# A change to a kernel

A Trainium2 kernel in raw Bass. Each change is traced through the code before it is run; then its result is given, and at the end why.

## The inputs

From the reference program:

~~~python
kernel_name = 'mk_seq_postln_d1_jaxref_r8_7190a7'
_drawn_inputs = setup_inputs
def setup_inputs(seed: int=0):
    np.random.seed(seed)
    _w = jnp.asarray
    def _L0_attn_setup():
        import jax, jax.numpy as jnp
        import numpy as np
        B, T, C, H = (2, 256, 128, 16)
        R = 32
        LORA_SCALE = 0.5
        HD = C // H
        def lora_linear(x, w, b, la, lb):
            return x @ w.T + b + LORA_SCALE * (x @ la.T @ lb.T)
        key = jax.random.key(seed)
        ks = jax.random.split(key, 8)
        std = 0.02
        return {'x': jax.random.normal(ks[0], (B, T, C), jnp.float32), 'w_attn': jax.random.normal(ks[1], (3 * C, C), jnp.float32) * std, 'b_attn': jnp.zeros((3 * C,), jnp.float32), 'la_attn': jax.random.normal(ks[2], (R, C), jnp.float32) * std, 'lb_attn': jax.random.normal(ks[3], (3 * C, R), jnp.float32) * std, 'w_proj': jax.random.normal(ks[4], (C, C), jnp.float32) * std, 'b_proj': jnp.zeros((C,), jnp.float32), 'la_proj': jax.random.normal(ks[5], (R, C), jnp.float32) * std, 'lb_proj': jax.random.normal(ks[6], (C, R), jnp.float32) * std}
    _L0_attn_in = _L0_attn_setup()
    def _L0_ffn_setup():
        import jax, jax.numpy as jnp
        import numpy as np
        NUM_EXPERTS = 8
        TOP_K = 2
        B, T, D, F = (4, 256, 128, 352)
        key = jax.random.key(seed)
        ks = jax.random.split(key, 5)
        return {'x': jax.random.normal(ks[0], (B, T, D), dtype=jnp.float32), 'router_w': jax.random.normal(ks[1], (D, NUM_EXPERTS), dtype=jnp.float32) * 0.02, 'gate_proj': jax.random.normal(ks[2], (NUM_EXPERTS, D, F), dtype=jnp.float32) * 0.02, 'up_proj': jax.random.normal(ks[3], (NUM_EXPERTS, D, F), dtype=jnp.float32) * 0.02, 'down_proj': jax.random.normal(ks[4], (NUM_EXPERTS, F, D), dtype=jnp.float32) * 0.02}
    _L0_ffn_in = _L0_ffn_setup()
    _d = {'L0_attn_x': _L0_attn_in['x'], 'L0_attn_w_attn': _L0_attn_in['w_attn'], 'L0_attn_b_attn': _L0_attn_in['b_attn'], 'L0_attn_la_attn': _L0_attn_in['la_attn'], 'L0_attn_lb_attn': _L0_attn_in['lb_attn'], 'L0_attn_w_proj': _L0_attn_in['w_proj'], 'L0_attn_b_proj': _L0_attn_in['b_proj'], 'L0_attn_la_proj': _L0_attn_in['la_proj'], 'L0_attn_lb_proj': _L0_attn_in['lb_proj'], 'L0_ffn_router_w': _L0_ffn_in['router_w'], 'L0_ffn_gate_proj': _L0_ffn_in['gate_proj'], 'L0_ffn_up_proj': _L0_ffn_in['up_proj'], 'L0_ffn_down_proj': _L0_ffn_in['down_proj']}
    _x0 = _d['L0_attn_x']
    _d['L0_attn_x'] = jax.random.normal(jax.random.fold_in(jax.random.key(seed), 1), (4, 512, 128), dtype=_x0.dtype)
    del _x0
    return _d
def setup_inputs(seed=0):
    import zlib
    import numpy as np
    out = dict(_drawn_inputs(seed))
    spreads = {'L0_attn_b_attn': (0.0, 0.398), 'L0_attn_b_proj': (0.0, 0.1)}
    factors = {'L0_attn_w_attn': 8.0,
     'L0_attn_la_attn': 8.0,
     'L0_attn_lb_attn': 8.0,
     'L0_attn_la_proj': 8.0,
     'L0_attn_lb_proj': 8.0,
     'L0_ffn_router_w': 8.0,
     'L0_ffn_gate_proj': 8.0,
     'L0_ffn_up_proj': 8.0,
     'L0_ffn_down_proj': 8.0}
    for name, (base, spread) in spreads.items():
        noise = np.random.default_rng([zlib.crc32(name.encode()), seed]).standard_normal(out[name].shape)
        drawn = base * np.exp(spread * noise) if base else spread * noise
        out[name] = jnp.asarray(drawn.astype(out[name].dtype))
    for name, factor in factors.items():
        out[name] = (out[name] * factor).astype(out[name].dtype)
    return out
~~~

## The kernel

This version passes the check below. Parts that the changes do not touch are left out, as marked.

~~~python
from contextlib import ExitStack
import concourse.bass as bass
from concourse import mybir
ALU = mybir.AluOpType
ACT = mybir.ActivationFunctionType
F32 = mybir.dt.float32
BF16 = mybir.dt.bfloat16
I32 = mybir.dt.int32
U32 = mybir.dt.uint32
AX_X = mybir.AxisListType.X
P = 128
def causal_attention_then_top2_experts(
    nc: bass.Bass,
    x: bass.AP, w_attn: bass.AP, b_attn: bass.AP, la_attn: bass.AP, lb_attn: bass.AP,
    w_proj: bass.AP, b_proj: bass.AP, la_proj: bass.AP, lb_proj: bass.AP,
    router_w: bass.AP, gate_proj: bass.AP, up_proj: bass.AP, down_proj: bass.AP,
    out: bass.AP, parts_scratch: bass.AP, rows_scratch: bass.AP, chosen_scratch: bass.AP,
):
    B, T, C = x.shape
    H = 16
    D = C // H
    LORA_R = la_attn.shape[0]
    LORA_SCALE = 0.5
    SCALE = float(D) ** -0.5
    EPS = 1e-5
    NEG = -3.0e38
    E = router_w.shape[1]
    F = gate_proj.shape[2]
    TOKENS = B * T
    NT = TOKENS // P
    TB = T // P
    HQ = 4
    QPB = H // HQ
    G = B * QPB
    PARTS = 3
    PRODUCTS = 6
    ROWS = D * PRODUCTS
    ALL_ROWS = ROWS + PARTS
    Q_SLOTS = ((0, 3, 0), (3, 2, 1), (5, 1, 2))
    K_SLOTS = ((0, 3, None), (3, 2, None), (5, 1, None))
    HALF = P // 2
    FC = [(c, min(P, F - c)) for c in range(0, F, P)]
    NFC = len(FC)
    REGION = TOKENS + 2 * P
    MAX_TILES = TOKENS // P
    ET = (2 * TOKENS + E * (P - 1)) // P
    ROW = C + 2
    NO_ROW = 1 << 20
    ONE_ONE = 0x3F803F80
    RING = 8
    OUT_RING = 4
    POOL_ADDS = (1, 2, 3)
# ... lines 53 to 56 left out
    with ExitStack() as ctx:
        def sb(name, shape, dt=F32):
            return ctx.enter_context(nc.sbuf_tensor(name, shape, dt))
        def pb(name, shape, dt=F32):
            return ctx.enter_context(nc.psum_tensor(name, shape, dt))
        def sem(name):
            return ctx.enter_context(nc.semaphore(name))
        X = sb("X", [P, NT, C])
        WA = sb("WA", [P, 3, C])
        WP = sb("WP", [P, C])
        LB = sb("LB", [P, 4, LORA_R])
        LA = sb("LA", [LORA_R, 2, C])
        lbT = sb("lbT", [LORA_R, 4, P])
        WT = sb("WT", [P, 3, C])
        WPT = sb("WPT", [P, C])
        RW = sb("RW", [P, E])
# ... lines 73 to 75 left out
        identf = sb("identf", [P, P])
        identb = sb("identb", [P, P], BF16)
        before = sb("before", [P, P], BF16)
# ... lines 79 to 83 left out
        PW = [(TB - kb) * P for kb in range(TB)]
        POFF = [HQ * sum(PW[:kb]) for kb in range(TB)]
# ... lines 86 to 91 left out
        EARLY = 8 * T
# ... lines 93 to 95 left out
        early_taken = [0]
        def reuse(*shape):
            n = 1
            for extent in shape:
                n *= extent
            flat = early[:, early_taken[0]:early_taken[0] + n]
            early_taken[0] += n
            assert early_taken[0] <= EARLY
            names = "abcd"[:len(shape)]
            return flat.rearrange(f"p ({' '.join(names)}) -> p {' '.join(names)}",
                                  **{name: extent for name, extent in zip(names[1:], shape[1:])})
# ... lines 107 to 112 left out
        MAX_ROWS = HQ * PARTS * TB
# ... lines 114 to 116 left out
        Y = reuse(TB, C)
        yT = reuse(T)
        XR = reuse(TB, C)
# ... lines 120 to 124 left out
        mv = sb("mv", [P, TB, 2])
        veps = sb("veps", [P, TB])
        shift1 = sb("shift1", [P, TB])
        rstd = sb("rstd", [P, TB])
        minus_half = sb("minus_half", [P, TB])
        x1T = reuse(T)
        rows = reuse(2, TB, ROW)
        numbers = sb("numbers", [P, 2, NT], I32)
        lanes = sb("lanes", [P, TB, E])
        sc = sb("sc", [P, TB, E])
        top = sb("top", [P, TB, 8])
        topi = sb("topi", [P, TB, 8], U32)
        topf = sb("topf", [P, 2, TB])
        hot = sb("hot", [P, 2, TB, E])
        hots = sb("hots", [P, TB, E], BF16)
        hot_sum = sb("hot_sum", [P, E], BF16)
        carry = sb("carry", [P, E], BF16)
        ranks = sb("ranks", [P, 2, TB, E])
        rank = sb("rank", [P, 2, TB])
        place = sb("place", [P, 2, TB], U32)
        gap = sb("gap", [P, TB])
        egap = sb("egap", [P, TB])
        steps16 = sb("steps16", [P, E, MAX_TILES])
        over = reuse(E, MAX_TILES)
        count = sb("count", [P, E])
        ntiles = sb("ntiles", [P, E])
# ... lines 151 to 165 left out
        GUW = sb("GUW", [P, E, 2, F])
        DW = sb("DW", [P, E, NFC, C])
        taken = [0]
        def take(n):
            taken[0] += n
            return free_p[:, taken[0] - n:taken[0]]
# ... lines 172 to 180 left out
        misc = pb("misc", [P, T])
# ... lines 182 to 203 left out
        fT_full, fT_out, proj_full = sem("fT_full"), sem("fT_out"), sem("proj_full")
        dchain = sem("dchain")
        stats_ready, veps_ready, rstd_ready = sem("stats_ready"), sem("veps_ready"), sem("rstd_ready")
        x1_ready, x1T_full, x1T_out = sem("x1_ready"), sem("x1T_full"), sem("x1T_out")
        router_full, scores_copied, hot_ready, gap_ready, egap_ready = sem("router_full"), sem("scores_copied"), sem("hot_ready"), sem("gap_ready"), sem("egap_ready")
        shift1_ready, residual_done, prefix_read = sem("shift1_ready"), sem("residual_done"), sem("prefix_read")
        prefix_full, place_ready, numbered, scattered = sem("prefix_full"), sem("place_ready"), sem("numbered"), sem("scattered")
        fills_ready, tables_ready, filled = sem("fills_ready"), sem("tables_ready"), sem("filled")
        experts_loaded = sem("experts_loaded")
        xg_loaded = [sem(f"xg_loaded{i}") for i in range(RING)]
        xgT_full, xgT_ready = sem("xgT_full"), sem("xgT_ready")
        gate_full, gu_full, silu_done, h_ready = sem("gate_full"), sem("gu_full"), sem("silu_done"), sem("h_ready")
        hT_full, hT_ready, y_full, ys_ready = sem("hT_full"), sem("hT_ready"), sem("y_full"), sem("ys_ready")
# ... lines 217 to 219 left out
        S_UNITS = [(3, 0, 2), (3, 2, 2), (2, 0, 2), (2, 2, 2), (1, 0, 4), (0, 0, 4)]
        T_UNITS = [(0, 0, 2), (0, 2, 2), (1, 0, 2), (1, 2, 2), (2, 0, 4), (3, 0, 4)]
        NU = len(S_UNITS)
        MASKED_FROM = G - 2
        def q_slot(g, u):
            return u % 3 if g < 2 else (0, 2, 1, 2, 1, 2)[u]
        def k_slot(g, u):
            return (1, 0, 0, 2, 0, 1)[u] if g < G - 2 else u % 3
        def s_view(u, n):
            qb, _, heads = S_UNITS[u]
            return slot[n][:, :].rearrange("p (a c k) -> p a c k", a=2, k=[128, 256, 512, 512][qb])[:, :, 0:heads // 2, 0:(qb + 1) * P]
        def t_view(u, n):
            kb, _, heads = T_UNITS[u]
            return slot[n][:, :].rearrange("p (a c k) -> p a c k", a=2, k=[512, 512, 256, 128][kb])[:, :, 0:heads // 2, 0:PW[kb]]
        def p_view(par, kb):
            return Pt[:, par, POFF[kb]:POFF[kb] + HQ * PW[kb]].rearrange("p (h q) -> p h q", h=HQ)
        def number_column(j):
            return rows[:, j, :, C:C + 1].rearrange("p t a -> p (t a)").bitcast(I32)
        W_DMAS = 3
        LATE_DMAS = 4
        STACK_DMAS = 2 * 2 * 16
        LOOP_FROM = 8
        LOOP_ENDS = LOOP_FROM + (ET - 1 - LOOP_FROM) // RING * RING
        def expert_steps(eng, step):
            for s in range(LOOP_FROM):
                step(s, s % RING)
            with eng.Fori(0, (LOOP_ENDS - LOOP_FROM) // RING) as i:
                for r in range(RING):
                    step(RING * i + (LOOP_FROM + r), (LOOP_FROM + r) % RING)
            for s in range(LOOP_ENDS, ET + 2):
                step(s, s % RING)
        block = ctx.enter_context(nc.Block())
        @block.sync
        def _(sp):
# ... lines 254 to 261 left out
            def store_parts(b):
                for s, split, slots in ((0, qsplit, Q_SLOTS), (1, ksplit, K_SLOTS)):
                    sp.wait_ge(split, b + 1)
                    dst = parts_scratch[b, s].rearrange("(p e) t -> p e t", e=PRODUCTS)
                    for first, n, part in slots:
                        src = parts[b][:, s, 0:n, :] if part is None else parts[b][:, s, part:part + 1, :].broadcast_to([P, n, T])
                        sp.dma_start(dst[:, first:first + n, :], src).then_inc(parts_stored[s][b], 16)
            def load_stacks(b):
                if b:
                    sp.wait_ge(stacks_loaded, STACK_DMAS * b)
                for s in range(2):
                    sp.wait_ge(parts_stored[s][b], 16 * PARTS)
                    src = parts_scratch[b, s].rearrange("(j a r) t -> a r j t", a=2, r=D * PRODUCTS)
                    for a in range(2):
                        stack = (Qs, Ks)[s][HALF * a:HALF * a + ROWS, QPB * b:QPB * (b + 1)].rearrange("p g c t -> p (g c) t")
                        sp.dma_start(stack, src[a]).then_inc(stacks_loaded, 16)
            def store_maxrows(g):
                sp.wait_ge(mT_copied, g + 1)
                for a in range(2):
                    row = HALF * a + ROWS
                    n = MAX_ROWS // 2
                    sp.dma_start(Qs[row:row + PARTS, g].rearrange("e c (t q) -> e (c t) q", q=P),
                                 mT[n * a:n * (a + 1), g % 2, :]).then_inc(maxrows[g % 2], 16)
            def load_expert(e):
                for w, src in enumerate((gate_proj, up_proj)):
                    sp.dma_start(GUW[:, e, w, :], src[e]).then_inc(experts_loaded, 16)
                full = F // P
                sp.dma_start(DW[:, e, 0:full, :], down_proj[e, 0:full * P, :].rearrange("(k p) c -> p k c", p=P)).then_inc(experts_loaded, 16)
                sp.dma_start(DW[0:F - full * P, e, full, :], down_proj[e, full * P:F, :]).then_inc(experts_loaded, 16)
# ... lines 291 to 317 left out
            def first_row(j):
                return sp.value_load(row_of[0:1, bass.ds(j, 1)], min_val=0, max_val=E * REGION - P)
            def load_rows(j, ring, at=None):
                if at is None:
                    at = first_row(j)
                sp.dma_start(xg[:, ring, :], rows_scratch[bass.ds(at, P), :]).then_inc(xg_loaded[ring], 16)
            first_rows = [first_row(j) for j in range(4)]
            sp.wait_ge(scattered, 16 + 2 * TB * B * 16)
            sp.wait_ge(filled, 16 * E)
            sp.wait_ge(pv_done, G)
            for j in range(RING):
                load_rows(j, j, first_rows[j] if j < len(first_rows) else None)
            with sp.Fori(1, ET // RING) as i:
                for r in range(RING):
# ... lines 332 to 343 left out
                if b == B - 1:
                    sp.wait_ge(last_half, 1)
                sp.dma_start(out_tiles[:, b * TB:(b + 1) * TB, :], X[:, b * TB:(b + 1) * TB, :]).then_inc(out_stored, 16)
            sp.wait_ge(out_stored, 16 * B)
        @block.gpsimd
        def _(pool):
            pool.dma_start(RW[:, :], router_w).then_inc(scattered, 16)
            pool.memset(identf[:, :], 0.0).then_inc(ident0, 1)
            pool.memset(pick[:, :], 0.0).then_inc(ident0, 1)
            pool.memset(tri[:, :], 0.0).then_inc(ident0, 1)
            pool.wait_ge(ident0, 3)
            pool.affine_select(out=identf[:, :], in_=identf[:, :], compare_op=ALU.not_equal, fill=1.0,
                               base=0, pattern=[[-1, P]], channel_multiplier=1).then_inc(ident_ready, 1)
# ... lines 357 to 365 left out
            pool.wait_ge(ident_ready, 1)
            pool.tensor_copy(identb[:, :], identf[:, :]).then_inc(consts_ready, 1)
            pool.memset(tri_after[:, :], 0.0).then_inc(ident0, 1)
            pool.wait_ge(ident0, 5)
            upper = tri_after[0:HALF, :]
            pool.affine_select(out=upper, in_=upper, compare_op=ALU.is_ge, fill=NEG,
                               base=-HALF, pattern=[[1, P]], channel_multiplier=-1).then_inc(mask_ready, 1)
            pool.memset(ones_rows[:, :].bitcast(I32), ONE_ONE).then_inc(ones_ready, 1)
            pool.wait_ge(mask_ready, 2)
            for mask in (tri, tri_after):
# ... lines 376 to 396 left out
            pool.wait_ge(ident0, 8)
            pool.memset(fill[:, :, C:C + 1].bitcast(I32), NO_ROW).then_inc(lists_ready, 1)
            pool.wait_ge(xT_full, B)
            pool.wait_ge(late_loaded, 16 * LATE_DMAS)
# ... lines 401 to 403 left out
            def split_max(g):
                pool.wait_ge(max_done, NU * g + NU)
                if g >= 2:
                    pool.wait_ge(mT_full, g - 1)
                m = negm[:, g % 2]
                r = mrest[:, g % 2]
                p = [mparts[:, g % 2, :, e] for e in range(PARTS)]
                pool.tensor_copy(p[0], m).then_inc(mchain, 1)
                pool.wait_ge(mchain, 3 * g + 1)
                pool.tensor_tensor(r, m, p[0], ALU.subtract).then_inc(mchain, 1)
                pool.wait_ge(mchain, 3 * g + 2)
                pool.tensor_copy(p[1], r).then_inc(mchain, 1)
                pool.wait_ge(mchain, 3 * g + 3)
                pool.tensor_tensor(p[2], r, p[1], ALU.subtract).then_inc(mparts_ready, 1)
            def select(g, kb):
                pool.wait_ge(exp_done, NU * g + [2, 4, 5, 6][kb])
                v = p_view(g % 2, kb)[:, :, 0:P]
                pool.affine_select(out=v, in_=v, compare_op=ALU.is_ge, fill=0.0, base=0,
                                   pattern=[[0, HQ], [1, P]], channel_multiplier=-1).then_inc(selected, 1)
            def inverse_deviation(b):
                pool.wait_ge(stats_ready, b + 1)
                pool.tensor_scalar(veps[:, :], mv[:, :, 1], EPS, None, ALU.add).then_inc(veps_ready, 1)
                pool.wait_ge(veps_ready, b + 1)
                pool.tensor_tensor(rstd[:, :], veps[:, :], minus_half[:, :], ALU.pow).then_inc(rstd_ready, 1)
            def number_rows(b):
                pool.wait_ge(scattered, 16 + 2 * TB * 16 * b)
                for j in range(2):
                    pool.tensor_copy(number_column(j), numbers[:, j, b * TB:(b + 1) * TB])
                pool.wait_ge(x1_ready, b + 1)
                pool.tensor_copy(rows[:, 1, :, 0:C], rows[:, 0, :, 0:C])
                pool.tensor_copy(X[:, b * TB:(b + 1) * TB, :], rows[:, 0, :, 0:C]).then_inc(numbered, 1)
            def scatter_rows(b, n):
                j, t = n // TB, n % TB
                if n == 0:
                    pool.wait_ge(place_ready, b + 1)
                    pool.wait_ge(numbered, b + 1)
                pool.indirect_dma_start(rows_scratch, bass.IndirectOffsetOnAxis(place[:, j, t:t + 1], 0),
                                        rows[:, j, t, :], None).then_inc(scattered, 16)
            def first_step(g):
                b = g // 4 - 2
                if b >= 0:
                    scatter_rows(b, 3)
                select(g, 0)
                if b >= 0:
                    scatter_rows(b, 4)
                select(g, 1)
                if b >= 0:
                    scatter_rows(b, 5)
                select(g, 2)
                select(g, 3)
                split_max(g + 2)
                if b >= 0:
                    scatter_rows(b, 6)
            def second_step(g):
                b = g // 4 - 2
                if b >= 0:
                    scatter_rows(b, 7)
                select(g, 0)
                if g >= 4:
                    inverse_deviation(g // 4 - 1)
                select(g, 1)
                select(g, 2)
                select(g, 3)
                split_max(g + 2)
            def third_step(g):
                select(g, 0)
                if g >= 4:
                    number_rows(g // 4 - 1)
                select(g, 1)
                select(g, 2)
                select(g, 3)
                split_max(g + 2)
            def fourth_step(g):
                select(g, 0)
                if g >= 4:
                    for n in range(3):
                        scatter_rows(g // 4 - 1, n)
                select(g, 1)
                select(g, 2)
                select(g, 3)
                split_max(g + 2)
            split_max(0)
            split_max(1)
            pool.wait_ge(v_out, B)
            for b in range(B):
                first_step(4 * b)
                second_step(4 * b + 1)
                if b < B - 1:
                    third_step(4 * b + 2)
                    fourth_step(4 * b + 3)
            number_rows(B - 2)
            for n in range(2 * TB):
                scatter_rows(B - 2, n)
            inverse_deviation(B - 1)
            number_rows(B - 1)
            for n in range(2 * TB):
                scatter_rows(B - 1, n)
            def wait_counted(semaphore, count_):
                pool.wait_ge(semaphore, count_)
                pool.sem_inc(pool_passed, 1)
            def scatter_results(j, ring):
                wait_counted(ys_ready, j + 1)
                pool.indirect_dma_start(chosen_scratch, bass.IndirectOffsetOnAxis(xg[:, ring, C:C + 1].bitcast(U32), 0),
                                        ys[:, ring % OUT_RING, :], None, bounds_check=2 * TOKENS - 1,
                                        oob_is_err=False).then_inc(y_scattered[ring], 16)
# ... lines 509 to 513 left out
            def last_deviation(b):
                pool.wait_ge(stats_ready, B + b + 1)
                pool.tensor_scalar(veps2[:, b], mv2[:, b, :, 1], EPS, None, ALU.add).then_inc(veps_ready, 1)
                pool.wait_ge(veps_ready, B + b + 1)
                pool.tensor_tensor(rstd2[:, b], veps2[:, b], minus_half[:, :], ALU.pow).then_inc(rstd_ready, 1)
# ... lines 519 to 526 left out
        def _(act):
# ... lines 528 to 531 left out
            for b in range(B):
                act.wait_ge(xT_full, b + 1)
                if b >= 2:
                    act.wait_ge(v_full, b - 1)
                act.activation(xT[:, b % 2, :], misc[:, :], ACT.Copy).then_inc(xT_out, 1)
                for s, full, split, done in ((0, q_full, qsplit, q_out), (1, k_full, ksplit, k_out)):
                    act.wait_ge(full, b + 1)
# ... lines 539 to 542 left out
                    src = slot[2 * (b % 2)][:, s * T:(s + 1) * T]
                    act.activation(parts[b][:, s, 0, :], src, ACT.Identity, bias=bqk[:, s:s + 1]).then_inc(done, 1)
                    act.activation(qk[:, s, :], src, ACT.Identity, bias=bqk[:, s:s + 1]).then_inc(done, 1)
            def copy_mT(g):
                act.wait_ge(mT_full, g + 1)
                act.activation(mT[:, g % 2, :], miscb[0:MAX_ROWS, 0:P], ACT.Copy).then_inc(mT_copied, 1)
            def copy_pv(g):
                act.wait_ge(pv_done, g + 1)
                if g >= 1:
                    act.wait_ge(yT_full, g)
                act.activation(pvs[:, :], pvo[:, :], ACT.Copy).then_inc(pvs_copied, 1)
            def copy_yT(b):
                act.wait_ge(fT_full, b + 1)
                act.activation(yT[:, :], misc[:, :], ACT.Copy).then_inc(fT_out, 1)
            def normed(b):
                act.wait_ge(shift1_ready, b + 1)
                act.wait_ge(scattered, 16 + 2 * TB * 16 * b)
                for t in range(TB):
                    last = act.activation(rows[:, 0, t, 0:C], XR[:, t, :], ACT.Identity, bias=shift1[:, t:t + 1], scale=rstd[:, t:t + 1])
                last.then_inc(x1_ready, 1)
            def copy_x1(b):
                act.wait_ge(x1T_full, b + 1)
                act.activation(x1T[:, :], misc[:, :], ACT.Copy).then_inc(x1T_out, 1)
            def copy_scores(b):
                act.wait_ge(router_full, b + 1)
                act.activation(sc[:, :, :].rearrange("p t e -> p (t e)"), misc[:, 0:TB * E], ACT.Copy).then_inc(scores_copied, 1)
            def exp_gap(b):
                act.wait_ge(gap_ready, b + 1)
                act.activation(egap[:, :], gap[:, :], ACT.Exp).then_inc(egap_ready, 1)
            def exp(g, u):
                kb, h0, heads = T_UNITS[u]
                act.wait_ge(scores_for_exp, NU * g + u + 1)
                if u == 0 and g >= 2:
                    act.wait_ge(pv_done, g - 1)
                act.activation(p_view(g % 2, kb)[:, h0:h0 + heads, :].rearrange("p (c a) q -> p a c q", a=2), t_view(u, k_slot(g, u)), ACT.Exp,
                               scale=SCALE).then_inc(exp_done, 1)
            def step(g):
                k, b = g % 4, g // 4 - 1
                if k == 1 and b >= 0:
                    copy_yT(b)
                if k == 2 and b >= 0:
                    normed(b)
                exp(g, 0)
                if k == 2 and b >= 0:
                    copy_x1(b)
                if k == 3 and b >= 0:
                    exp_gap(b)
                exp(g, 1)
                if g >= 1:
                    copy_pv(g - 1)
                if g + 1 < G:
                    copy_mT(g + 1)
                exp(g, 2)
                if k == 2 and b >= 0:
                    copy_scores(b)
                exp(g, 3)
                exp(g, 4)
                exp(g, 5)
            copy_mT(0)
            for b in range(2):
                for s in range(2):
                    act.wait_ge(parts_stored[s][b], 16 * PARTS)
            act.wait_ge(ksplit, B)
            act.wait_ge(v_full, B)
            for g in range(G):
# ... lines 608 to 619 left out
            def silu(s, two):
                act.wait_ge(gate_full, s + 1)
                if not isinstance(s, int) or s >= 2:
                    act.wait_ge(h_ready, s - 1)
                act.activation(sg[:, two, :], slot[two][:, 0:F], ACT.Silu).then_inc(silu_done, 1)
            def weigh(j, ring, freed):
                act.wait_ge(y_full, j + 1)
                if freed is not None:
                    act.wait_ge(y_scattered[(ring - OUT_RING) % RING], freed)
                act.activation(ys[:, ring % OUT_RING, :], pvo[:, 0:C], ACT.Copy, scale=xg[:, ring, C + 1:C + 2]).then_inc(ys_ready, 1)
            def expert_step(s, m):
                if not isinstance(s, int) or s < ET:
                    silu(s, m % 2)
                if not isinstance(s, int) or s >= 2:
                    j = s - 2
                    ring = (m - 2) % RING
                    if isinstance(s, int):
                        freed = 16 * ((j - OUT_RING) // RING + 1) if j >= OUT_RING else None
                    else:
                        freed = 16 * ((j - OUT_RING - (ring - OUT_RING) % RING) // RING + 1)
                    weigh(j, ring, freed)
# ... lines 641 to 648 left out
        def _(dve):
            chain = [0]
            def link(instruction):
                instruction.then_inc(dchain, 1)
                chain[0] += 1
                dve.wait_ge(dchain, chain[0])
# ... lines 655 to 657 left out
            dve.tensor_scalar(lbT[:, :, :].rearrange("r j p -> r (j p)"), slot[1][0:LORA_R, 0:T], LORA_SCALE, None,
                              ALU.mult).then_inc(weights_out, 1)
            dve.wait_ge(weights_full, 2)
            dve.tensor_copy(WT[:, :, :].rearrange("p j c -> p (j c)"), slot[2][:, 0:3 * C]).then_inc(weights_out, 1)
# ... lines 662 to 681 left out
            def row_max(g, u):
                qb, h0, heads = S_UNITS[u]
                dve.wait_ge(scores_for_max, NU * g + u + 1)
                if u == 0 and g >= 2:
                    dve.wait_ge(mparts_ready, g - 1)
                dve.tensor_reduce(negm[:, g % 2, :, h0 // 2:(h0 + heads) // 2, qb], s_view(u, q_slot(g, u)), AX_X, ALU.max,
                                  negate=True).then_inc(max_done, 1)
            def normalize(g):
                i = g % QPB
                dve.wait_ge(yT_full, g + 1)
                v = misc[:, :].rearrange("p (t h e) -> p t h e", t=TB, h=HQ)
                dve.reciprocal(rl[:, :, :], v[:, :, :, D]).then_inc(rl_ready, 1)
                dve.wait_ge(rl_ready, g + 1)
                dve.tensor_tensor(Y[:, :, i * HQ * D:(i + 1) * HQ * D].rearrange("p t (h d) -> p t h d", h=HQ), v[:, :, :, 0:D],
                                  rl[:, :, :].rearrange("p t (h a) -> p t h a", a=1).broadcast_to([P, TB, HQ, D]),
                                  ALU.mult).then_inc(y_done, 1)
            def statistics(src, mean_variance):
                for t in range(TB):
                    last = dve.bn_stats(stats[:, t, :], src[:, t, :])
                link(last)
                for t in range(TB):
                    last = dve.bn_aggr(mean_variance[:, t, :], stats[:, t, :])
                last.then_inc(stats_ready, 1)
            def residual(b):
                dve.wait_ge(proj_full, b + 1)
                dve.tensor_tensor(XR[:, :, :].rearrange("p t c -> p (t c)"), misc[:, :],
                                  X[:, b * TB:(b + 1) * TB, :].rearrange("p t c -> p (t c)"), ALU.add).then_inc(residual_done, 1)
            def deviations(b):
                dve.wait_ge(residual_done, b + 1)
                statistics(XR, mv)
            def shift_mean(b):
                dve.wait_ge(rstd_ready, b + 1)
                dve.scalar_tensor_tensor(out=shift1[:, :], in0=mv[:, :, 0], scalar=-1.0, in1=rstd[:, :],
                                         op0=ALU.mult, op1=ALU.mult).then_inc(shift1_ready, 1)
            def choose(b):
                dve.wait_ge(scores_copied, b + 1)
# ... lines 718 to 720 left out
                for t in range(TB):
                    last = dve.max_index(topi[:, t, :], top[:, t, :], sc[:, t, :])
                dve.tensor_tensor(gap[:, :], top[:, :, 1], top[:, :, 0], ALU.subtract).then_inc(gap_ready, 1)
                link(last)
                link(dve.tensor_copy(topf[:, :, :].rearrange("p j t -> p t j"), topi[:, :, 0:2]))
# ... lines 726 to 730 left out
                with nc.allow_low_precision(reason="counts up to four are exact in bf16"):
                    dve.tensor_reduce(hot_sum[:, :], hots[:, :, :].rearrange("p t e -> p e t"), AX_X, ALU.add).then_inc(hot_ready, 1)
            def place_rows(b):
                dve.wait_ge(egap_ready, b + 1)
                link(dve.tensor_scalar(gap[:, :], egap[:, :], 1.0, None, ALU.add))
                link(dve.reciprocal(gap[:, :], gap[:, :]))
                dve.tensor_copy(rows[:, 0, :, C + 1], gap[:, :])
                dve.tensor_tensor(rows[:, 1, :, C + 1], gap[:, :], egap[:, :], ALU.mult)
                dve.wait_ge(prefix_full, b + 1)
                if b == B - 1:
                    dve.tensor_copy(count[:, :], misc[:, TB * E:TB * E + E])
                for j in range(2):
                    last = dve.tensor_tensor(ranks[:, j], hot[:, j], misc[:, 0:TB * E].rearrange("p (t e) -> p t e", e=E), ALU.mult)
                last.then_inc(prefix_read, 1)
                dve.wait_ge(prefix_read, b + 1)
                link(dve.tensor_reduce(rank[:, :, :], ranks[:, :, :, :], AX_X, ALU.add))
                dve.tensor_tensor(carry[:, :], carry[:, :], hot_sum[:, :], ALU.add)
                dve.scalar_tensor_tensor(out=place[:, :, :], in0=topf[:, :, :], scalar=float(REGION), in1=rank[:, :, :],
                                         op0=ALU.mult, op1=ALU.add).then_inc(place_ready, 1)
            def step(g):
                k, b, scores = g % 4, g // 4 - 1, g + 2 < G
                for u in range(NU):
                    if u == NU - 1 and g >= 1:
                        if k == 2 and b >= 0:
                            choose(b)
                        normalize(g - 1)
                        if k == 1 and b >= 0:
                            shift_mean(b)
                    if scores:
                        row_max(g + 2, u)
                    if u == 2 and k == 1 and b >= 0:
                        residual(b)
                    if u == 3 and k == 1 and b >= 0:
                        deviations(b)
                    if u == 1 and k == 3 and b >= 0:
                        place_rows(b)
# ... lines 767 to 802 left out
            dve.scalar_tensor_tensor(out=row_of[:, :], in0=expert_f[:, :], scalar=float(REGION), in1=first_f[:, :],
                                     op0=ALU.mult, op1=ALU.add).then_inc(tables_ready, 1)
            def copy_xT(j, two):
                dve.wait_ge(xgT_full, j + 1)
                if not isinstance(j, int) or j >= 2:
                    dve.wait_ge(gu_full, j - 1)
                dve.tensor_copy(xgT[:, two, :], misc[:, 0:P]).then_inc(xgT_ready, 1)
            def copy_hT(j, two):
                dve.wait_ge(hT_full, j + 1)
                if not isinstance(j, int) or j >= 2:
                    dve.wait_ge(y_full, j - 1)
                src = slot[2][:, two * T:two * T + NFC * P]
                dve.tensor_copy(hT[:, two, 0:NFC - 1].rearrange("p k t -> p (k t)"), src[:, 0:(NFC - 1) * P])
                dve.tensor_copy(hT[0:FC[-1][1], two, NFC - 1, :], src[0:FC[-1][1], (NFC - 1) * P:NFC * P]).then_inc(hT_ready, 1)
            def hidden(s, two):
                dve.wait_ge(silu_done, s + 1)
                dve.wait_ge(gu_full, s + 1)
                dve.tensor_tensor(hid[:, two, :], slot[two][:, T:T + F], sg[:, two, :], ALU.mult).then_inc(h_ready, 1)
            def expert_step(s, m):
                static = isinstance(s, int)
                if not static or s + 1 < ET:
                    copy_xT(s + 1, (m + 1) % 2)
                if not static or 1 <= s <= ET:
                    copy_hT(s - 1, (m - 1) % 2)
                if not static or s < ET:
                    hidden(s, m % 2)
            copy_xT(0, 0)
            expert_steps(dve, expert_step)
            def shift(b):
                dve.wait_ge(rstd_ready, B + b + 1)
                dve.scalar_tensor_tensor(out=shift2[:, b], in0=mv2[:, b, :, 0], scalar=-1.0, in1=rstd2[:, b],
                                         op0=ALU.mult, op1=ALU.mult).then_inc(shift_ready, 1)
# ... lines 835 to 851 left out
        def _(pe):
            def transpose_x(b):
                pe.wait_ge(x_loaded[b], 16)
                if b:
                    pe.wait_ge(xT_out, b)
                for t in range(TB):
                    last = pe.transpose(misc[:, t * P:(t + 1) * P], X[:, b * TB + t, :], identf[:, :])
                last.then_inc(xT_full, 1)
# ... lines 860 to 890 left out
            def half(tile, a):
                return tile[HALF * a:HALF * (a + 1)]
            def mask_piece(dst, rows_, piece):
                n, width = dst.shape[1], dst.shape[2]
                return dst, rows_, piece.rearrange("p (o k) -> p o k", o=1).broadcast_to([HALF, n, width])
# ... lines 896 to 929 left out
            def transpose_max(g):
                pe.wait_ge(mparts_ready, g + 1)
                pe.transpose(miscb[0:MAX_ROWS, 0:P], mparts[:, g % 2].rearrange("p a e c t -> p (a e c t)"), identb[:, :]).then_inc(mT_full, 1)
            def weighted_values(g, kb):
                if g >= MASKED_FROM:
                    pe.wait_ge(exp_done, NU * g + [2, 4, 5, 6][kb])
                else:
                    pe.wait_ge(selected, TB * g + kb + 1)
                if kb == 0:
                    pe.wait_ge(pvs_copied, g)
                for h in range(HQ):
                    last = pe.matmul(pvo[32 * h:32 * h + D + 1, kb * P:T], V9[:, g, kb, h, :], p_view(g % 2, kb)[:, h, :],
                                     start=(kb == 0), stop=(kb == TB - 1))
                if kb == TB - 1:
                    last.then_inc(pv_done, 1)
            def transpose_pv(g):
                pe.wait_ge(pvs_copied, g + 1)
                for t in range(TB):
                    last = pe.transpose(misc[:, t * P:(t + 1) * P], pvs[:, t * P:(t + 1) * P], identf[:, :])
                last.then_inc(yT_full, 1)
            def transpose_y(b):
                pe.wait_ge(y_done, QPB * b + QPB)
                for t in range(TB):
                    last = pe.transpose(misc[:, t * P:(t + 1) * P], Y[:, t, :], identf[:, :])
                last.then_inc(fT_full, 1)
            def project(b):
                pe.wait_ge(fT_out, b + 1)
                for t in range(TB):
                    last = pe.matmul(misc[:, t * C:(t + 1) * C], yT[:, t * P:(t + 1) * P], WPT[:, :], start=True, stop=True)
                last.then_inc(proj_full, 1)
            def transpose_x1(b):
                pe.wait_ge(x1_ready, b + 1)
                for t in range(TB):
                    last = pe.transpose(misc[:, t * P:(t + 1) * P], rows[:, 0, t, 0:C], identf[:, :])
                last.then_inc(x1T_full, 1)
            def route(b):
                pe.wait_ge(x1T_out, b + 1)
                for t in range(TB):
                    last = pe.matmul(misc[:, t * E:(t + 1) * E], x1T[:, t * P:(t + 1) * P], RW[:, :], start=True, stop=True)
                last.then_inc(router_full, 1)
            def count_before(b):
                pe.wait_ge(hot_ready, b + 1)
                pe.matmul(misc[:, 0:TB * E], before[:, :], hots[:, :, :].rearrange("p t e -> p (t e)"), start=True, stop=False, skip_group_check=True)
                for t in range(TB - 1):
                    n = TB - 1 - t
                    pe.matmul(misc[:, (t + 1) * E:TB * E].rearrange("p (t e) -> p t e", e=E), onesb[:, :],
                              hots[:, t:t + 1, :].broadcast_to([P, n, E]), start=False, stop=False, skip_group_check=True)
                pe.matmul(misc[:, 0:TB * E].rearrange("p (t e) -> p t e", e=E), onesb[:, :],
                          carry[:, :].rearrange("p (a e) -> p a e", a=1).broadcast_to([P, TB, E]), start=False, stop=False, skip_group_check=True)
                pe.matmul(misc[:, TB * E:TB * E + E], onesb[:, :], carry[:, :], start=False, stop=False, skip_group_check=True)
                pe.matmul(misc[:, TB * E:TB * E + E], onesb[:, :], hot_sum[:, :], start=False, stop=True,
                          skip_group_check=True).then_inc(prefix_full, 1)
            def step(g):
                k, b = g % 4, g // 4 - 1
# ... lines 984 to 1052 left out
                def slot_free(u):
                    if n + u >= 3:
                        pe.wait_ge(exp_done, NU * (G - 2) + n + u - 2)
                    else:
                        pe.wait_ge(exp_done, NU * (G - 2))
                        pe.wait_ge(max_done, NU * G)
# ... lines 1059 to 1126 left out
            def transpose_rows(j, ring):
                if isinstance(j, int):
                    pe.wait_ge(xg_loaded[ring], 16 * (j // RING + 1))
                else:
                    pe.wait_ge(xg_loaded[ring], 16 * ((j - ring) // RING + 1))
                if not isinstance(j, int) or j >= 1:
                    pe.wait_ge(xgT_ready, j)
                pe.transpose(misc[:, 0:P], xg[:, ring, 0:C], identf[:, :]).then_inc(xgT_full, 1)
            def gate_up(s, two, e):
                pe.wait_ge(xgT_ready, s + 1)
                if not isinstance(s, int) or s >= 2:
                    pe.wait_ge(h_ready, s - 1)
                for w, full in enumerate((gate_full, gu_full)):
                    pe.matmul(slot[two][:, w * T:w * T + F], xgT[:, two, :],
                              GUW[:, bass.ds(e, 1), w, :].rearrange("p e f -> p (e f)"), start=True, stop=True).then_inc(full, 1)
            def transpose_hidden(j, two):
                pe.wait_ge(h_ready, j + 1)
                for k, (f0, fn) in enumerate(FC):
                    last = pe.transpose(slot[2][0:fn, two * T + k * P:two * T + (k + 1) * P], hid[:, two, f0:f0 + fn], identf[:, :])
                last.then_inc(hT_full, 1)
            def down(j, two, e):
                pe.wait_ge(hT_ready, j + 1)
                if not isinstance(j, int) or j >= 1:
                    pe.wait_ge(ys_ready, j)
                for k, (f0, fn) in enumerate(FC):
                    last = pe.matmul(pvo[:, 0:C], hT[0:fn, two, k, :], DW[0:fn, bass.ds(e, 1), k, :].rearrange("p e c -> p (e c)"),
                                     start=(k == 0), stop=(k == NFC - 1))
                last.then_inc(y_full, 1)
            def expert_number(j):
                return pe.value_load(expert_of[0:1, bass.ds(j, 1)], min_val=0, max_val=E - 1)
# ... lines 1157 to 1181 left out
_INS = ['L0_attn_x', 'L0_attn_w_attn', 'L0_attn_b_attn', 'L0_attn_la_attn', 'L0_attn_lb_attn', 'L0_attn_w_proj',
        'L0_attn_b_proj', 'L0_attn_la_proj', 'L0_attn_lb_proj', 'L0_ffn_router_w', 'L0_ffn_gate_proj',
        'L0_ffn_up_proj', 'L0_ffn_down_proj']
_OUTS = [((4, 512, 128), 'float32')]
def kernel(**inputs):
# ... lines 1187 to 1192 left out
    for name in _INS:
        a = _np.ascontiguousarray(inputs[name])
        arrays[f"in_{name}_dram"] = a
        args.append(nc.dram_tensor(f"in_{name}_dram", a.shape, _mybir.dt.from_np(a.dtype), kind="ExternalInput").ap())
    for i, (shape, dtype) in enumerate(_OUTS):
        dt = _mybir.dt.from_np(_np.dtype(dtype))
        args.append(nc.dram_tensor(f"out_{i}_dram", shape, dt, kind="ExternalOutput").ap())
    args.append(nc.dram_tensor("parts_scratch", (4, 2, 128 * 6, 512), _mybir.dt.bfloat16).ap())
    args.append(nc.dram_tensor("rows_scratch", (8 * (2048 + 256), 130), _mybir.dt.float32).ap())
    args.append(nc.dram_tensor("chosen_scratch", (2 * 2048, 128), _mybir.dt.float32).ap())
# ... lines 1203 to 1206 left out
~~~

## The check

Each version is built for the chip and then run in the instruction-level simulator with its race detector on. The run must end, and the outputs must be finite and agree with the reference within bounds. A version can fail by a data race, a semaphore race, a deadlock, NaN or inf, wrong values, a read of memory that it has not written, or a refusal by the build. The simulator fills memory that was never written with NaN and refuses most reads of bytes that still belong to an earlier tile.

## Change 1, to the kernel above

~~~diff
--- before.py
+++ after.py
@@ -128,7 +128,7 @@
         rstd = sb("rstd", [P, TB])
         minus_half = sb("minus_half", [P, TB])
         x1T = reuse(T)
-        rows = reuse(2, TB, ROW)
+        rows = sb("rows", [P, 2, 2, TB, ROW])
         numbers = sb("numbers", [P, 2, NT], I32)
         lanes = sb("lanes", [P, TB, E])
         sc = sb("sc", [P, TB, E])
@@ -141,7 +141,7 @@
         carry = sb("carry", [P, E], BF16)
         ranks = sb("ranks", [P, 2, TB, E])
         rank = sb("rank", [P, 2, TB])
-        place = sb("place", [P, 2, TB], U32)
+        place = sb("place", [P, 2, 2, TB], U32)
         gap = sb("gap", [P, TB])
         egap = sb("egap", [P, TB])
         steps16 = sb("steps16", [P, E, MAX_TILES])
@@ -207,7 +207,9 @@
         x1_ready, x1T_full, x1T_out = sem("x1_ready"), sem("x1T_full"), sem("x1T_out")
         router_full, scores_copied, hot_ready, gap_ready, egap_ready = sem("router_full"), sem("scores_copied"), sem("hot_ready"), sem("gap_ready"), sem("egap_ready")
         shift1_ready, residual_done, prefix_read = sem("shift1_ready"), sem("residual_done"), sem("prefix_read")
-        prefix_full, place_ready, numbered, scattered = sem("prefix_full"), sem("place_ready"), sem("numbered"), sem("scattered")
+        prefix_full, place_ready, numbered = sem("prefix_full"), sem("place_ready"), sem("numbered")
+        scattered = [sem(f"scattered{b}") for b in range(B)]
+        rw_loaded = sem("rw_loaded")
         fills_ready, tables_ready, filled = sem("fills_ready"), sem("tables_ready"), sem("filled")
         experts_loaded = sem("experts_loaded")
         xg_loaded = [sem(f"xg_loaded{i}") for i in range(RING)]
@@ -233,8 +235,8 @@
             return slot[n][:, :].rearrange("p (a c k) -> p a c k", a=2, k=[512, 512, 256, 128][kb])[:, :, 0:heads // 2, 0:PW[kb]]
         def p_view(par, kb):
             return Pt[:, par, POFF[kb]:POFF[kb] + HQ * PW[kb]].rearrange("p (h q) -> p h q", h=HQ)
-        def number_column(j):
-            return rows[:, j, :, C:C + 1].rearrange("p t a -> p (t a)").bitcast(I32)
+        def number_column(b, j):
+            return rows[:, b % 2, j, :, C:C + 1].rearrange("p t a -> p (t a)").bitcast(I32)
         W_DMAS = 3
         LATE_DMAS = 4
         STACK_DMAS = 2 * 2 * 16
@@ -322,7 +324,8 @@
                     at = first_row(j)
                 sp.dma_start(xg[:, ring, :], rows_scratch[bass.ds(at, P), :]).then_inc(xg_loaded[ring], 16)
             first_rows = [first_row(j) for j in range(4)]
-            sp.wait_ge(scattered, 16 + 2 * TB * B * 16)
+            for b in range(B):
+                sp.wait_ge(scattered[b], 2 * TB * 16)
             sp.wait_ge(filled, 16 * E)
             sp.wait_ge(pv_done, G)
             for j in range(RING):
@@ -347,7 +350,7 @@
             sp.wait_ge(out_stored, 16 * B)
         @block.gpsimd
         def _(pool):
-            pool.dma_start(RW[:, :], router_w).then_inc(scattered, 16)
+            pool.dma_start(RW[:, :], router_w).then_inc(rw_loaded, 16)
             pool.memset(identf[:, :], 0.0).then_inc(ident0, 1)
             pool.memset(pick[:, :], 0.0).then_inc(ident0, 1)
             pool.memset(tri[:, :], 0.0).then_inc(ident0, 1)
@@ -426,38 +429,37 @@
                 pool.wait_ge(veps_ready, b + 1)
                 pool.tensor_tensor(rstd[:, :], veps[:, :], minus_half[:, :], ALU.pow).then_inc(rstd_ready, 1)
             def number_rows(b):
-                pool.wait_ge(scattered, 16 + 2 * TB * 16 * b)
+                if b >= 2:
+                    pool.wait_ge(scattered[b - 2], 2 * TB * 16)
                 for j in range(2):
-                    pool.tensor_copy(number_column(j), numbers[:, j, b * TB:(b + 1) * TB])
+                    pool.tensor_copy(number_column(b, j), numbers[:, j, b * TB:(b + 1) * TB])
                 pool.wait_ge(x1_ready, b + 1)
-                pool.tensor_copy(rows[:, 1, :, 0:C], rows[:, 0, :, 0:C])
-                pool.tensor_copy(X[:, b * TB:(b + 1) * TB, :], rows[:, 0, :, 0:C]).then_inc(numbered, 1)
+                pool.tensor_copy(rows[:, b % 2, 1, :, 0:C], rows[:, b % 2, 0, :, 0:C])
+                pool.tensor_copy(X[:, b * TB:(b + 1) * TB, :], rows[:, b % 2, 0, :, 0:C]).then_inc(numbered, 1)
             def scatter_rows(b, n):
                 j, t = n // TB, n % TB
                 if n == 0:
                     pool.wait_ge(place_ready, b + 1)
                     pool.wait_ge(numbered, b + 1)
-                pool.indirect_dma_start(rows_scratch, bass.IndirectOffsetOnAxis(place[:, j, t:t + 1], 0),
-                                        rows[:, j, t, :], None).then_inc(scattered, 16)
+                pool.indirect_dma_start(rows_scratch, bass.IndirectOffsetOnAxis(place[:, b % 2, j, t:t + 1], 0),
+                                        rows[:, b % 2, j, t, :], None).then_inc(scattered[b], 16)
             def first_step(g):
                 b = g // 4 - 2
                 if b >= 0:
+                    scatter_rows(b, 2)
+                select(g, 0)
+                select(g, 1)
+                select(g, 2)
+                if b >= 0:
                     scatter_rows(b, 3)
-                select(g, 0)
-                if b >= 0:
-                    scatter_rows(b, 4)
-                select(g, 1)
-                if b >= 0:
-                    scatter_rows(b, 5)
-                select(g, 2)
                 select(g, 3)
                 split_max(g + 2)
                 if b >= 0:
-                    scatter_rows(b, 6)
+                    scatter_rows(b, 4)
             def second_step(g):
                 b = g // 4 - 2
                 if b >= 0:
-                    scatter_rows(b, 7)
+                    scatter_rows(b, 5)
                 select(g, 0)
                 if g >= 4:
                     inverse_deviation(g // 4 - 1)
@@ -465,19 +467,23 @@
                 select(g, 2)
                 select(g, 3)
                 split_max(g + 2)
-            def third_step(g):
-                select(g, 0)
                 if g >= 4:
                     number_rows(g // 4 - 1)
+            def third_step(g):
+                b = g // 4 - 2
+                select(g, 0)
                 select(g, 1)
                 select(g, 2)
+                if b >= 0:
+                    scatter_rows(b, 6)
+                    scatter_rows(b, 7)
                 select(g, 3)
                 split_max(g + 2)
             def fourth_step(g):
                 select(g, 0)
                 if g >= 4:
-                    for n in range(3):
-                        scatter_rows(g // 4 - 1, n)
+                    scatter_rows(g // 4 - 1, 0)
+                    scatter_rows(g // 4 - 1, 1)
                 select(g, 1)
                 select(g, 2)
                 select(g, 3)
@@ -491,7 +497,8 @@
                 if b < B - 1:
                     third_step(4 * b + 2)
                     fourth_step(4 * b + 3)
-            number_rows(B - 2)
+            for n in (6, 7):
+                scatter_rows(B - 3, n)
             for n in range(2 * TB):
                 scatter_rows(B - 2, n)
             inverse_deviation(B - 1)
@@ -556,9 +563,10 @@
                 act.activation(yT[:, :], misc[:, :], ACT.Copy).then_inc(fT_out, 1)
             def normed(b):
                 act.wait_ge(shift1_ready, b + 1)
-                act.wait_ge(scattered, 16 + 2 * TB * 16 * b)
+                if b >= 2:
+                    act.wait_ge(scattered[b - 2], 2 * TB * 16)
                 for t in range(TB):
-                    last = act.activation(rows[:, 0, t, 0:C], XR[:, t, :], ACT.Identity, bias=shift1[:, t:t + 1], scale=rstd[:, t:t + 1])
+                    last = act.activation(rows[:, b % 2, 0, t, 0:C], XR[:, t, :], ACT.Identity, bias=shift1[:, t:t + 1], scale=rstd[:, t:t + 1])
                 last.then_inc(x1_ready, 1)
             def copy_x1(b):
                 act.wait_ge(x1T_full, b + 1)
@@ -580,8 +588,6 @@
                 k, b = g % 4, g // 4 - 1
                 if k == 1 and b >= 0:
                     copy_yT(b)
-                if k == 2 and b >= 0:
-                    normed(b)
                 exp(g, 0)
                 if k == 2 and b >= 0:
                     copy_x1(b)
@@ -598,6 +604,8 @@
                 exp(g, 3)
                 exp(g, 4)
                 exp(g, 5)
+                if k == 1 and b >= 0:
+                    normed(b)
             copy_mT(0)
             for b in range(2):
                 for s in range(2):
@@ -734,8 +742,8 @@
                 dve.wait_ge(egap_ready, b + 1)
                 link(dve.tensor_scalar(gap[:, :], egap[:, :], 1.0, None, ALU.add))
                 link(dve.reciprocal(gap[:, :], gap[:, :]))
-                dve.tensor_copy(rows[:, 0, :, C + 1], gap[:, :])
-                dve.tensor_tensor(rows[:, 1, :, C + 1], gap[:, :], egap[:, :], ALU.mult)
+                dve.tensor_copy(rows[:, b % 2, 0, :, C + 1], gap[:, :])
+                dve.tensor_tensor(rows[:, b % 2, 1, :, C + 1], gap[:, :], egap[:, :], ALU.mult)
                 dve.wait_ge(prefix_full, b + 1)
                 if b == B - 1:
                     dve.tensor_copy(count[:, :], misc[:, TB * E:TB * E + E])
@@ -745,7 +753,9 @@
                 dve.wait_ge(prefix_read, b + 1)
                 link(dve.tensor_reduce(rank[:, :, :], ranks[:, :, :, :], AX_X, ALU.add))
                 dve.tensor_tensor(carry[:, :], carry[:, :], hot_sum[:, :], ALU.add)
-                dve.scalar_tensor_tensor(out=place[:, :, :], in0=topf[:, :, :], scalar=float(REGION), in1=rank[:, :, :],
+                if b >= 2:
+                    dve.wait_ge(scattered[b - 2], 2 * TB * 16)
+                dve.scalar_tensor_tensor(out=place[:, b % 2], in0=topf[:, :, :], scalar=float(REGION), in1=rank[:, :, :],
                                          op0=ALU.mult, op1=ALU.add).then_inc(place_ready, 1)
             def step(g):
                 k, b, scores = g % 4, g // 4 - 1, g + 2 < G
@@ -960,9 +970,11 @@
             def transpose_x1(b):
                 pe.wait_ge(x1_ready, b + 1)
                 for t in range(TB):
-                    last = pe.transpose(misc[:, t * P:(t + 1) * P], rows[:, 0, t, 0:C], identf[:, :])
+                    last = pe.transpose(misc[:, t * P:(t + 1) * P], rows[:, b % 2, 0, t, 0:C], identf[:, :])
                 last.then_inc(x1T_full, 1)
             def route(b):
+                if b == 0:
+                    pe.wait_ge(rw_loaded, 16)
                 pe.wait_ge(x1T_out, b + 1)
                 for t in range(TB):
                     last = pe.matmul(misc[:, t * E:(t + 1) * E], x1T[:, t * P:(t + 1) * P], RW[:, :], start=True, stop=True)
~~~

### Trace

1. Hunks in order.
   - `rows` leaves the `reuse` carve of `early` and becomes its own `[P, 2, 2, TB, ROW]`, with the first free index being block parity. `place` gains the same parity index.
   - Semaphore `scattered` becomes a list of B = 4, and `rw_loaded` is new.
   - `number_column` takes b.
   - SP's single wait becomes four waits for `2 * TB * 16` = 128.
   - The RW load increments `rw_loaded`.
   - `number_rows`, `scatter_rows`, `normed`, `place_rows` and `transpose_x1` index by `b % 2`. The first four use or wait on the per-block semaphore.
   - Pool's step functions distribute the scatters differently. `number_rows` moves from third_step to the end of second_step, and the tail changes to match.
   - ACT's `normed` moves from the start of step k == 2 to the end of step k == 1.
   - `route(0)` waits on `rw_loaded`.

2. Space. `rows` costs 2*2*4*130*4 = 8320 bytes per partition and `place` adds 32. Several allocations (Qs, Ks, V9, the constants) are left out, so the total cannot be formed, and the author's use of `reuse` hints at some pressure. `early` itself keeps its size of EARLY = 4096 floats. This stays a residual doubt. The semaphore count rises by 3 + 1 against the 256 on the core, of which some are reserved.

3. What moves inside `early`? `over = reuse(E, MAX_TILES)` and any later carve slide down 1040 floats, into bytes that `rows` used to hold. `rows` no longer has accesses there, so no scatter DMA can still be reading them. `over` is named beside `count`, which `place_rows(B - 1)` copies at the very end. Its writer is in left-out lines, but a tile-overflow table cannot be computed before `count`. The first-phase users of `early` are finished long before that, since Y, XR and x1T share the same carve.

4. Is every scatter issued exactly once? Pool runs g = 0..13.
   - Block 0: fourth_step(7) issues n = 0, 1. first_step(8) has b = 0 and issues 2, 3, 4. second_step(9) issues 5. third_step(10) issues 6, 7. Eight in all.
   - Block 1: fourth_step(11) issues 0, 1; first_step(12) issues 2, 3, 4; second_step(13) issues 5. third_step(14) is never called, and the tail's `for n in (6,7): scatter_rows(B - 3, n)` has B - 3 = 1.
   - Block 2: all eight in the tail. Block 3: all eight at the end.
   - Each `scattered[b]` thus reaches 8*16 = 128, which is what every waiter asks for. A wait for the full total cannot be met by a subset of the increments, so the sharing of one semaphore by eight DMAs is harmless.

5. Is `number_rows` called for each block? second_step(5) gives 0, 9 gives 1, 13 gives 2, and the tail gives 3. The removed tail call `number_rows(B - 2)` is the one now at the end of second_step(13), in the same place in Pool's order.

6. Can the earlier `number_rows(0)` deadlock Pool? At the end of second_step(5) it waits `x1_ready` 1. That comes from `normed(0)` after exp(5,5) on ACT, which needs `shift1_ready` 1. DVE posts that in step 5 at u = 5, after `rstd_ready` 1, which Pool posts through `inverse_deviation(0)` earlier in second_step(5). split_max(7) precedes `number_rows` and needs row_max(7,5), which follows `shift_mean(0)` on DVE; that chain is closed too. `normalize(4)` needs copy_pv(4), done in ACT step 5 after exp(5,1). copy_mT(6) uses split_max(6), done in first_step(4). The selects for g = 5 are already issued, so PE's weighted values for 4 and 5 are not held. PE's `step` body is partly left out, but nothing in Pool's step 6 is required for exp(5,5): select(6,0) itself waits on exp of g = 6, which ACT runs after `normed`. No cycle appears.

7. ACT's move: the end of step 5 and the start of step 6 are adjacent in ACT's order, both before exp(6,0). Block indices agree: g = 5 and g = 6 both give b = 0. The last block's call is in left-out lines and is not altered.

8. Waits on the recycled parity. `normed(2)` in step 13 and `number_rows(2)` wait `scattered[0]`, complete after third_step(10). `normed(3)` waits `scattered[1]`. Pool issues its n = 6, 7 right after second_step(13), whose `number_rows(2)` needs only `normed(2)`. Since those scatters precede block 2's `place_ready` wait, nothing circles through block 3. `place_rows(2)` runs in DVE step 15 and waits `scattered[0]`; block 3 waits `scattered[1]`. All are satisfiable.

9. Suspicion: does `place_rows` write `rows[:, b % 2, 0, :, C + 1]` before its new `dve.wait_ge(scattered[b - 2], ...)`, while block b-2's scatter may still read it? Both weight writes follow `dve.wait_ge(egap_ready, b + 1)`. That increment comes from ACT's `exp_gap(b)`, issued after `normed(b)`, which had waited for `scattered[b - 2]`; ACT is strict FIFO, and the gap itself also depends on x1. The order holds for b = 2 and 3. For b = 0 and 1 the bytes are fresh.

10. Other overlaps. `normed(b)` rewriting `rows[:, b % 2, 0]` follows the transposes of b-2, since ACT's copy_x1(b-2) waited for them. It also follows Pool's copy to X, since the scatters were issued after `numbered`. Pool's column C, DVE's column C+1 and ACT's 0:C are disjoint. With b+1 on the other parity, `normed(b+1)` cannot touch a source still scattered for b. Does losing the `scattered` wait expose XR, shift1 or rstd? Rewriting XR for b+1 needs `proj_full`, hence ACT's copy_yT(b+1), after `normed(b)`. shift1 and rstd follow `residual` through `stats_ready`, so they are closed as well.

11. Scatters of different blocks may now be in flight together into `rows_scratch`. Places are REGION times expert plus rank, with `carry` making ranks distinct over blocks, so rows do not repeat. The eight scatters of one block were already mutually unordered. SP reads only after all four waits and `filled`.

12. RW: the old order came through `normed` waiting for 16. Now `route(0)` waits `rw_loaded` 16 before the first read by PE, and later routes are behind it on PE.

13. Shapes and operands: `place[:, b % 2]` is [P, 2, TB] like topf and rank, and the offset `place[:, b % 2, j, t:t + 1]` stays [P, 1]. `number_column` still yields [P, TB] I32 at 4-byte alignment. Both columns and all of 0:C are written for j = 0, 1 before the first scatter of each parity, which waits `place_ready` and `numbered`.

14. No fault was found. The riskiest new access is DVE's weight write to a recycled parity ahead of its own scatter wait, closed by `egap_ready` behind `normed`'s wait on `scattered[b - 2]`. What remains is SBUF space and the left-out bodies. The forecast is a pass.

Verdict before the run: it passes the check (chance of passing: 85 in 100).

### Result

The version passed the check. It also gave the right result on a Trainium2 chip.

## Why change 1 passed

A near version failed with a data race:

~~~text
RaceCondition: Single-core race (core 0)
WRITE(place) without proper synchronization with prior op READ(place) that updates scattered0 to 16, but this WRITE only waited on scattered0 >= 0.
Prior Instruction I-903 :  PL DMACopy out=[dt.float32@rows_scratch_set:[[130, 18432], [1, 130]]] in=[dt.float32@rows_set:[[2080, 128], [1, 130]], dt.uint32@place_set:[[8, 128], [1, 1]], R[Pool_last_index_901]] queue=qPoolDynamic mode=Copy oob_is_err=True cce_op=AluOpType.bypass single_packet=False ant_dge_precooked=False  update:S[scattered0]+=16
[cut]
~~~

From that version to this one:

~~~diff
--- before.py
+++ after.py
@@ -142,5 +142,5 @@
         ranks = sb("ranks", [P, 2, TB, E])
         rank = sb("rank", [P, 2, TB])
-        place = sb("place", [P, 2, TB], U32)
+        place = sb("place", [P, 2, 2, TB], U32)
         gap = sb("gap", [P, TB])
         egap = sb("egap", [P, TB])
@@ -442,5 +442,5 @@
                     pool.wait_ge(place_ready, b + 1)
                     pool.wait_ge(numbered, b + 1)
-                pool.indirect_dma_start(rows_scratch, bass.IndirectOffsetOnAxis(place[:, j, t:t + 1], 0),
+                pool.indirect_dma_start(rows_scratch, bass.IndirectOffsetOnAxis(place[:, b % 2, j, t:t + 1], 0),
                                         rows[:, b % 2, j, t, :], None).then_inc(scattered[b], 16)
             def first_step(g):
@@ -754,5 +754,7 @@
                 link(dve.tensor_reduce(rank[:, :, :], ranks[:, :, :, :], AX_X, ALU.add))
                 dve.tensor_tensor(carry[:, :], carry[:, :], hot_sum[:, :], ALU.add)
-                dve.scalar_tensor_tensor(out=place[:, :, :], in0=topf[:, :, :], scalar=float(REGION), in1=rank[:, :, :],
+                if b >= 2:
+                    dve.wait_ge(scattered[b - 2], 2 * TB * 16)
+                dve.scalar_tensor_tensor(out=place[:, b % 2], in0=topf[:, :, :], scalar=float(REGION), in1=rank[:, :, :],
                                          op0=ALU.mult, op1=ALU.add).then_inc(place_ready, 1)
             def step(g):
~~~

The tightest place is `place`, which each scatter DMA reads for its offsets and DVE rewrites per block. The kernel before the change had one copy. It was protected because `normed(b)` waited for `16 + 2 * TB * 16 * b` before `exp_gap(b)`, whose `egap_ready` gates `place_rows(b)`.

The change lets `normed(1)` run without that wait, so block 0's scatters can still be in flight. The near version kept the single copy: its message shows `place_set:[[8, 128]...`, 8 words a partition, while `rows_set:[[2080, 128]...` was already doubled. I-903 raises `scattered0` to 16, so it is block 0's first scatter. The WRITE "only waited on scattered0 >= 0"; it is likely `place_rows(1)`, since the message does not name it.

Here `out=place[:, b % 2]` sends block 1 to the other half. Block 2 returns to block 0's half after `dve.wait_ge(scattered[b - 2], 2 * TB * 16)`: 8 scatters of 16 make 128. For blocks 2 and 3, `egap_ready` behind `normed`'s wait gives the same order by another path. The rule, that an engine may overwrite a DMA's operand only once it knows the DMA complete, as by a wait for its full completion count, comes from the message and from the Trainium skill's DMA page.

The trace in hindsight. The forecast was right. Step 1 notes the second copy of `place`, which separates blocks 0 and 1, and steps 8 and 9 hold the ordering for blocks 2 and 3, but step 8 asks only whether the `place` wait can be met, and step 14 ranks the weight column riskiest; overwriting `place` under a scatter was never posed as a question. Step 8's "needs only `normed(2)`" is loose, not wrong: as the step's own first sentence says, `number_rows(2)` also waits for `scattered[0]` at 128, as `normed(2)` does, satisfied by block 0's eight scatters, the last issued in third_step(10). Step 3's "since Y, XR and x1T share the same carve" proves nothing: `reuse` hands out consecutive, disjoint ranges, and the writer of `over` is left out. Steps 6, 7 and 9 rest partly on left-out step bodies, including block 3's calls. The pass settles the doubts over SBUF space and those bodies.

To carry over. When a change splits one completion semaphore per block so that blocks may overlap, list every operand the DMAs read, the index table as well as the data. Check that each has a copy per block in flight, or a wait that shows the old reader complete, such as one for its full count, before it is rewritten.
